# A change to a kernel

A Trainium2 kernel in Tile for eight cores. Each change is traced through the code before it is run; then its result is given, and at the end why.

## The inputs

From the reference program:

~~~python
kernel_name = 'mk_rec_standalone_d1_rec_r8_756f7b'
_drawn_inputs = setup_float32
def setup_float32(seed: int=0):
    np.random.seed(seed)
    _w = jnp.asarray
    def _rec_inputs():
        import jax
        import jax.numpy as jnp
        _rk = jax.random.key(0)
        r_x = -7.10856e-05 + 0.999911 * jax.random.normal(jax.random.fold_in(_rk, 1), (512, 512, 64), jnp.float32)
        return r_x
    r_x = _rec_inputs()
    def _L0_rec_setup():
        import jax, jax.numpy as jnp
        import numpy as np
        B, DIM, C = (256, 512, 64)
        INTER = DIM // 4
        EPS = 1e-05
        key = jax.random.key(0)
        ks = jax.random.split(key, 14)
        def n(k, shape, scale=0.05):
            return jax.random.normal(k, shape, dtype=jnp.float32) * scale
        return {'x': jax.random.normal(ks[0], (B, DIM, C), dtype=jnp.float32), 'W1': n(ks[1], (C, INTER, DIM)), 'b1': n(ks[2], (C, INTER)), 'g1': 1.0 + n(ks[3], (C, INTER)), 'be1': n(ks[4], (C, INTER)), 'm1': n(ks[5], (C, INTER)), 'v1': jax.random.uniform(ks[6], (C, INTER), dtype=jnp.float32, minval=0.5, maxval=1.5), 'W2': n(ks[7], (C, DIM, INTER)), 'b2': n(ks[8], (C, DIM)), 'g2': 1.0 + n(ks[9], (C, DIM)), 'be2': n(ks[10], (C, DIM)), 'm2': n(ks[11], (C, DIM)), 'v2': jax.random.uniform(ks[12], (C, DIM), dtype=jnp.float32, minval=0.5, maxval=1.5)}
    _L0_rec_all = _L0_rec_setup()
    _L0_rec_in = {k: v for k, v in _L0_rec_all.items() if k in ('W1', 'b1', 'g1', 'be1', 'm1', 'v1', 'W2', 'b2', 'g2', 'be2', 'm2', 'v2')}
    del _L0_rec_all
    return {'r_x': r_x, 'L0_rec_W1': _L0_rec_in['W1'], 'L0_rec_b1': _L0_rec_in['b1'], 'L0_rec_g1': _L0_rec_in['g1'], 'L0_rec_be1': _L0_rec_in['be1'], 'L0_rec_m1': _L0_rec_in['m1'], 'L0_rec_v1': _L0_rec_in['v1'], 'L0_rec_W2': _L0_rec_in['W2'], 'L0_rec_b2': _L0_rec_in['b2'], 'L0_rec_g2': _L0_rec_in['g2'], 'L0_rec_be2': _L0_rec_in['be2'], 'L0_rec_m2': _L0_rec_in['m2'], 'L0_rec_v2': _L0_rec_in['v2']}
def setup_float32(seed=0):
    import zlib
    import numpy as np
    out = dict(_drawn_inputs(seed))
    spreads = {}
    factors = {'L0_rec_b1': 5.659,
     'L0_rec_g1': 4.965,
     'L0_rec_be1': 5.899,
     'L0_rec_m1': 5.697,
     'L0_rec_g2': 200.0,
     'L0_rec_be2': 24.268,
     'L0_rec_v2': 21.836}
    for name, (base, spread) in spreads.items():
        noise = np.random.default_rng([zlib.crc32(name.encode()), seed]).standard_normal(out[name].shape)
        drawn = base * np.exp(spread * noise) if base else spread * noise
        out[name] = jnp.asarray(drawn.astype(out[name].dtype))
    for name, factor in factors.items():
        out[name] = (out[name] * factor).astype(out[name].dtype)
    return out
def setup_inputs():
    return {k: jnp.asarray(v).astype(jnp.bfloat16) for k, v in setup_float32(0).items()}
~~~

## The kernel

This version passes the check below.

~~~python
from contextlib import ExitStack
from concourse import bass, mybir
from concourse.kernels.custom_comms.operand import get_peer_info
from concourse.libnrt import ArmIdentity
from concourse.masks import make_identity
BF = mybir.dt.bfloat16
F32 = mybir.dt.float32
ACT = mybir.ActivationFunctionType
ALU = mybir.AluOpType
EPS = 1e-5
AXES = ("core_a", "core_b", "hbm")
def input_shard_spec():
    spec = {"r_x": (None, None, AXES)}
    for n in ("b1", "g1", "be1", "m1", "v1", "b2", "g2", "be2", "m2", "v2"):
        spec["L0_rec_" + n] = (AXES, None)
    return spec
def kernel(tc, ins, outs):
    nc = tc.nc
    ET = mybir.EngineType
    x = ins["r_x"]
    p = {k[len("L0_rec_"):]: v for k, v in ins.items() if k != "r_x"}
    out = outs[0]
    NC = 8
    NJ = 4
    NQ = 4
    NSLOT = 5
    NCH = NJ * NQ
    cuts = {0: (16, 16, 16, 16, 16, 16, 32), 1: (32, 32, 32, 32), 2: (32, 32, 32, 32)}
    pieces = [(k, sum(cuts.get(k, (64, 64))[:i]), n) for k in range(NCH) for i, n in enumerate(cuts.get(k, (64, 64)))]
    arms = [ArmIdentity(k, n=128) for k in range(128)]
    by_logical = {a.logical: a for a in arms}
    def credit_table():
        rows = []
        for a in arms:
            row, used = [], 0
            if a.logical % 8 == 0:
                for r in (4, 5, 6, 7, 1, 2, 3):
                    to = by_logical[a.logical + r]
                    free = get_peer_info(a.pa, to.pa).peer_dma_mask & ~used
                    bit = free & -free
                    used |= bit
                    row.append((int(to), bit.bit_length() - 1))
            rows.append(tuple(row))
        return tuple(rows)
    table = credit_table()
    with ExitStack() as es:
        const = es.enter_context(tc.tile_pool(name="const", bufs=1))
        raw = es.enter_context(tc.tile_pool(name="raw", bufs=3))
        work = es.enter_context(tc.tile_pool(name="work", bufs=2))
        ypool = es.enter_context(tc.tile_pool(name="ypool", bufs=2 * NJ))
        tp = es.enter_context(tc.psum_pool(name="tp", bufs=3))
        hp = es.enter_context(tc.psum_pool(name="hp", bufs=2))
        yp = es.enter_context(tc.psum_pool(name="yp", bufs=3))
        recv = [const.tile([128, 7, 128, 8], BF, name=f"recv{s}") for s in range(NSLOT)]
        xn = [raw.tile([128, 512, NC], BF, name="x0", tag="raw")]
        W1n = raw.tile([128, NC, 512], BF, name="W1n", tag="raw")
        W2n = const.tile([128, NQ, 4, 2, 128], BF, name="W2n")
        W2r = const.tile([128, 3, 4, 2, 128], BF, name="W2r")
        relay = const.tile([128, 4, 2, 128], BF, name="relay")
        relay1 = const.tile([64, 256], BF, name="relay1")
        obuf = [const.tile([128, 64, 64], BF, name=f"o{i}") for i in range(4)]
        W1r = obuf[3][:, 0:16, :].rearrange("p d c -> p (d c)").rearrange("p (c d) -> p c d", c=2)
        W2r0 = obuf[3][:, 16:32, :].rearrange("p d c -> p (d c)").rearrange("p (c e i) -> p c e i", c=4, e=2)
        relay2 = obuf[2][0:64, 0:8, :].rearrange("p d c -> p (d c)")
        prm = const.tile([40, 5, 128], BF, name="prm")
        ident = const.tile([128, 128], BF, name="ident")
        w1v = p["W1"][:, :, :].rearrange("c i d -> i c d")
        w2v = p["W2"][:, :, :].rearrange("(r cp c2) (q p e) i -> r cp p q c2 (e i)", cp=2, c2=4, q=NQ, e=2)
        def load_w1(c0, rank):
            nc.sync.dma_start(out=W1n[:, c0:c0 + 2, :], in_=w1v[:, bass.ds(rank * NC + c0, 2), :])
        def w1_eighth(rank):
            c, h = divmod(rank // 2, 2)
            return slice(rank % 2 * 64, rank % 2 * 64 + 64), c, slice(h * 256, h * 256 + 256)
        def load_relay1():
            for arm in tc.SwitchCoreId([ET.SP], n=128):
                rank = arm.logical % 8
                i, c, d = w1_eighth(rank)
                nc.sync.dma_start(out=relay1[:] if rank else W1r[i, c, d], in_=w1v[i, 6 + c, d])
        def w2_quarter(rank):
            cp, c = divmod(rank // 2, 2)
            return slice(cp * 64, cp * 64 + 64), slice(c * 2, c * 2 + 2)
        def load_middle():
            for arm in tc.SwitchCoreId([ET.SP], n=128):
                rank = arm.logical % 8
                if rank == 0:
                    load_w1(4, 0)
                    load_x1(0)
                else:
                    if rank % 2 == 1:
                        _, c = w2_quarter(rank)
                        nc.sync.dma_start(
                            out=relay2.rearrange("p (c x) -> p c x", c=2), in_=w2v[0, rank // 4, :, 0, c, :]
                        )
                    else:
                        nc.sync.dma_start(
                            out=relay[0:64, 0:2, :, :].rearrange("p c e i -> p c (e i)"),
                            in_=w2v[0, 0, :, rank // 2, 0:2, :],
                        )
                    load_w2(W2n[:, 0, :, :, :], rank, 0)
                    load_w1(4, rank)
                    load_w1(6, rank)
        def load_x1(i):
            d = slice(i * 128, i * 128 + 128)
            nc.sync.dma_start(out=xn[1][:, d, :], in_=x[128:256, d, :])
        def load_w2(to, rank, q):
            for cp in range(2):
                nc.sync.dma_start(
                    out=to[cp * 64:cp * 64 + 64, :, :, :].rearrange("p c e i -> p c (e i)"), in_=w2v[rank, cp, :, q, :, :]
                )
        def load_p(eng, nm, layer):
            n = ("v", "g", "b", "m", "be").index(nm)
            if layer == 1:
                eng.dma_start(out=prm[32:40, n, :], in_=p[nm + "1"][:, :])
            else:
                eng.dma_start(
                    out=prm[0:32, n, :], in_=p[nm + "2"][:, :].flatten().rearrange("(r e) -> r e", e=128)
                )
        identf = const.tile([40, 40], F32, name="identf")
        pick = const.tile([128, NC * NQ], BF, name="pick")
        epsc = const.tile([40, 1], F32, name="epsc")
        st = const.tile([40, 2, 128], F32, name="st")
        sq = const.tile([40, 128], F32, name="sq")
        tmp = const.tile([40, 128], F32, name="tmpf")
        rs = const.tile([40, 128], F32, name="rs")
        hilo = const.tile([128, 128], BF, name="hilo")
        stT = const.tile([128, 2, 8], F32, name="stT")
        s2T = const.tile([128, 4, NQ, 2], F32, name="s2T")
        W1T = const.tile([128, NC, 4, 128], BF, name="W1T")
        W2T = const.tile([128, NQ, NC, 128], BF, name="W2T")
        warm = const.tile([128, 128], BF, name="warm")
        def w1_pair(c0, engines="v"):
            t = tp.tile([128, 2, 4, 128], BF, name="w1t", tag="tp")
            for c in range(2):
                for k in range(4):
                    nc.tensor.transpose(t[:, c, k, :], W1n[:, c0 + c, k * 128:(k + 1) * 128], ident[:])
            n = 2 // len(engines)
            for i, e in enumerate(engines):
                a, b = i * n, i * n + n
                (nc.scalar.copy if e == "a" else nc.vector.tensor_copy)(W1T[:, c0 + a:c0 + b, :, :], t[:, a:b, :, :])
        def w2_scale(q):
            if q > 0:
                with tc.If(pid != 0):
                    scale(nc.vector, W2n[:, q, :, :, :], q)
                return
            with tc.If(pid == 0) as first:
                scale(nc.vector, W2r0, q)
            with first.Else():
                scale(nc.vector, W2n[:, q, :, :, :], q)
        def scale(eng, w, q):
            s2 = s2T[:, :, q, :, None].to_broadcast([128, 4, 2, 128])
            eng.tensor_tensor(W2n[:, q, :, :, :], w, s2, op=ALU.mult)
        def scale_last():
            for arm in tc.SwitchCoreId([ET.Pool], n=128):
                if arm.logical % 8 == 0:
                    for q in (2, 3):
                        scale(nc.gpsimd, W2r[:, q - 1, :, :, :], q)
        def w2_turn(q, between=None):
            t = tp.tile([128, 4, 2, 128], BF, name="w2t", tag="tp")
            for c in range(4):
                for e in range(2):
                    nc.tensor.transpose(t[:, c, e, :], W2n[:, q, c, e, :], ident[:])
            if between:
                between()
            nc.vector.tensor_copy(
                W2T[:, q, :, :].rearrange("i (cp c) (e p) -> i cp c e p", cp=2, e=2),
                t[:].rearrange("i c e (cp p) -> i cp c e p", cp=2),
            )
        def w2_turn_half(q, h):
            t = tp.tile([128, 4, 2, 2, 32], F32, name="w2h", tag="tp")
            cols = ident[:].rearrange("k (cp h p) -> k h cp p", cp=2, h=2)[:, h, :, :]
            for c in range(4):
                for e in range(2):
                    nc.tensor.matmul(t[:, c, e, :, :], W2n[:, q, c, e, :], cols, start=True, stop=True)
            for e in range(2):
                nc.vector.tensor_copy(
                    W2T[:, q, :, :].rearrange("i (cp c) (e h p) -> i e h cp c p", cp=2, e=2, h=2)[:, e, h, :, :, :],
                    t[:].rearrange("i c e cp p -> i e cp c p")[:, e, :, :, :],
                )
        def x_part(j, xT, c0, k0, copy=None, spare=False):
            pool, tag = (hp, "h") if spare else (tp, "tp")
            t = pool.tile([128, 4, 2, 128], BF, name="xt", tag=tag)
            for c in range(4):
                for k in range(2):
                    d = slice((k0 + k) * 128, (k0 + k + 1) * 128)
                    nc.tensor.transpose(t[:, c, k, :], xn[j][:, d, c0 + c], ident[:])
            (copy or nc.vector.tensor_copy)(xT[:, :, k0:k0 + 2, :], t[:])
        def hidden_mm(xT, c0):
            ph = hp.tile([128, 2, 128], F32, name="ph", tag="h")
            for c in range(2):
                for k in range(4):
                    nc.tensor.matmul(
                        ph[:, c, :], W1T[:, c0 + c, k, :], xT[:, c0 % 4 + c, k, :], start=(k == 0), stop=(k == 3)
                    )
            return ph
        def hidden_act(ph, hT, c0):
            for c in range(2):
                hidden_act_1(ph[:, c, :], hT, c0 + c)
        def hidden_act_1(h, hT, c, vector=False):
            t, sc = stT[:, 1, c:c + 1], stT[:, 0, c:c + 1]
            if vector:
                nc.vector.tensor_scalar(hT[:, c, :], h, sc, t, op0=ALU.mult, op1=ALU.add)
                nc.vector.tensor_scalar(hT[:, c, :], hT[:, c, :], 0.0, None, op0=ALU.max)
            else:
                nc.scalar.activation(hT[:, c, :], h, ACT.Relu, bias=t, scale=sc)
        def hidden_split(xT, hT, c0, banks, vector=()):
            for c, (pool, tag) in zip((c0, c0 + 1), banks):
                ph = pool.tile([128, 128], F32, name="phs", tag=tag)
                for k in range(4):
                    nc.tensor.matmul(ph[:], W1T[:, c, k, :], xT[:, c % 4, k, :], start=(k == 0), stop=(k == 3))
                hidden_act_1(ph[:], hT, c, vector=(c in vector))
        def second_bias(q, c0, n=4, d0=0, d1=128, pool=yp, tag="y"):
            py = pool.tile([128, n, 2, (d1 - d0) // 2], F32, name="py", tag=tag)
            t2 = hilo[:].rearrange("r (e p) -> r e p", e=2)[:, :, d0 // 2:d1 // 2]
            for c in range(n):
                row = (c0 + c) * NQ + q
                nc.tensor.matmul(
                    py[:, c, :, :], pick[:, row:row + 1].to_broadcast([128, 128]), t2, start=(c == 0), stop=False
                )
            return py
        def second_mm(py, hT, q, c0, n=4, d0=0, d1=128):
            for c in range(n):
                w = W2T[:, q, c0 + c, :].rearrange("i (e p) -> i e p", e=2)[:, :, d0 // 2:d1 // 2]
                nc.tensor.matmul(py[:, c, :, :], hT[:, c0 + c, :], w, start=False, stop=(c == n - 1))
        def second_act(py, y, q, c0, n=4, d0=0, d1=128, at=0):
            d = slice(q % 2 * 128 + d0, q % 2 * 128 + d1)
            nc.scalar.activation(
                y[:, d, c0:c0 + n].rearrange("b (p e) c -> b c e p", e=2),
                py[:, :, :, (d0 - at) // 2:(d1 - at) // 2], ACT.Sigmoid,
            )
        def second(hT, y, q):
            for c0 in (0, 4):
                py = second_bias(q, c0)
                second_mm(py, hT, q, c0)
                second_act(py, y, q, c0)
        for j in range(1, NJ):
            xn.append(raw.tile([128, 512, NC], BF, name=f"x{j}", tag="raw"))
        def load_rest():
            for arm in tc.SwitchCoreId([ET.SP], n=128):
                rank = arm.logical % 8
                if rank == 0:
                    for i in range(1, 4):
                        load_x1(i)
                    for j, n in ((2, 2), (3, 2)):
                        for i in range(n):
                            d = slice(i * 512 // n, (i + 1) * 512 // n)
                            nc.sync.dma_start(out=xn[j][:, d, :], in_=x[j * 128:(j + 1) * 128, d, :])
                else:
                    if rank % 2 == 0:
                        for cp, c in ((0, slice(2, 4)), (1, slice(0, 4))):
                            nc.sync.dma_start(
                                out=relay[cp * 64:cp * 64 + 64, c, :, :].rearrange("p c e i -> p c (e i)"),
                                in_=w2v[0, cp, :, rank // 2, c, :],
                            )
                    for q in range(1, NQ):
                        load_w2(W2n[:, q, :, :, :], rank, q)
        def load_x_slowly(j, i):
            def part(ap):
                return ap.rearrange("p (g i r) c -> p i g (r c)", i=4, r=16)[:, i]
            nc.gpsimd.dma_start(out=part(xn[j][:]), in_=part(x[j * 128:(j + 1) * 128, :, :]))
        ys = {}
        def new_y(j, h):
            ys[j, h] = ypool.tile([128, 256, NC], BF, name="y", tag="y")
            return ys[j, h]
        keys = sorted({(k % NSLOT, d0) for k, d0, _ in pieces})
        cc = es.enter_context(
            tc.collective(
                replica_groups=[list(range(8))], shared_outs=[r[:] for r in recv] + [W1r, W2r0, W2r[:]],
                sems=len(keys) + NSLOT + 4,
            )
        )
        got = {(k, d0): cc.sems[keys.index((k % NSLOT, d0))] for k, d0, _ in pieces}
        credits = cc.sems[len(keys):-4]
        relayed1, relayed2, relayed, told = cc.sems[-4:]
        def inc_total(arm, base):
            return sum(
                get_peer_info(by_logical[base + r].pa, arm.pa).peer_dma_mask.bit_count() for r in range(1, 8)
            )
        def send_w1():
            for arm in tc.SwitchCoreId([ET.Pool], n=128):
                rank = arm.logical % 8
                to = by_logical[arm.logical - rank].pa
                if rank == 0:
                    cc.wait_entry_barrier(synchronizes=[recv[0][:]])
                else:
                    cc.remote_dma(
                        W1r[w1_eighth(rank)], relay1[:], remote_sem=relayed1, pid=to.pnc, routing_id=to.rid,
                        dma_engine_mask=get_peer_info(arm.pa, to).peer_dma_mask, local_sem=told,
                    )
        def take_weights():
            for arm in tc.SwitchCoreId([ET.Pool], n=128):
                rank = arm.logical % 8
                to = by_logical[arm.logical - rank].pa
                if rank == 0:
                    cc.wait_entry_barrier(synchronizes=[recv[0][:]])
                    n = sum(get_peer_info(by_logical[arm.logical + r].pa, to).peer_dma_mask.bit_count() for r in range(1, 8))
                    cc.wait_inc(relayed1, n, acquire=[W1r])
                    nc.gpsimd.tensor_copy(W1n[:, 6:8, :], W1r)
                    n = sum(get_peer_info(by_logical[arm.logical + r].pa, to).peer_dma_mask.bit_count() for r in (1, 3, 5, 7))
                    cc.wait_inc(relayed2, n, acquire=[W2r0])
                elif rank % 2 == 1:
                    cc.remote_dma(
                        W2r0[w2_quarter(rank)].rearrange("p c e i -> p (c e i)"), relay2,
                        remote_sem=relayed2, pid=to.pnc, routing_id=to.rid,
                        dma_engine_mask=get_peer_info(arm.pa, to).peer_dma_mask, local_sem=told,
                    )
        def pass_w2_on():
            for arm in tc.SwitchCoreId([ET.Pool], n=128):
                rank = arm.logical % 8
                to = by_logical[arm.logical - rank].pa
                if rank == 0:
                    cc.wait_entry_barrier(synchronizes=[recv[0][:]])
                    n = sum(get_peer_info(by_logical[arm.logical + r].pa, to).peer_dma_mask.bit_count() for r in (2, 4, 6))
                    cc.wait_inc(relayed, n, acquire=[W2r[:]])
                    scale(nc.gpsimd, W2r[:, 0, :, :, :], 1)
                elif rank % 2 == 0:
                    cc.remote_dma(
                        W2r[:, rank // 2 - 1, :, :, :].rearrange("p c e i -> p (c e i)"),
                        relay[:].rearrange("p c e i -> p (c e i)"),
                        remote_sem=relayed, pid=to.pnc, routing_id=to.rid,
                        dma_engine_mask=get_peer_info(arm.pa, to).peer_dma_mask, local_sem=told,
                    )
        def send(k):
            for kk, d0, nd in pieces:
                if kk == k:
                    send_piece(k, d0, nd, loads.get((k, d0 + nd), ()))
        loads = {
            (3, 64): [(2, 0)], (3, 128): [(2, 1)], (4, 64): [(2, 2)], (4, 128): [(2, 3)],
            (6, 64): [(3, 0)], (6, 128): [(3, 1)], (7, 64): [(3, 2)], (7, 128): [(3, 3)],
        }
        def send_piece(k, d0, nd, loads):
            sem = got[k, d0]
            j, q = divmod(k, NQ)
            s = k % NSLOT
            for arm in tc.SwitchCoreId([ET.Pool], n=128):
                rank = arm.logical % 8
                base = arm.logical - rank
                if rank == 0:
                    if k == 0 and d0 == 0:
                        cc.wait_entry_barrier(synchronizes=[recv[0][:]])
                    if k >= NSLOT and d0 == 0:
                        cc.wait_inc(credits[s], 1, block_collective=True)
                    cc.wait_inc(sem, inc_total(arm, base), acquire=[recv[s][:, :, d0:d0 + nd, :]])
                else:
                    if k >= NSLOT and d0 == 0:
                        cc.wait_inc(credits[s], 1, acquire=[recv[s][:]], block_collective=True)
                    to = by_logical[base].pa
                    info = get_peer_info(arm.pa, to)
                    dy = q % 2 * 128 + d0
                    cc.remote_dma(
                        recv[s][:, rank - 1, d0:d0 + nd, :].rearrange("p d c -> p (d c)"),
                        ys[j, q // 2][:, dy:dy + nd, :].rearrange("p d c -> p (d c)"),
                        remote_sem=sem, pid=to.pnc, routing_id=to.rid,
                        dma_engine_mask=info.peer_dma_mask, local_sem=told,
                    )
                    if k == 1:
                        nc.gpsimd.memset(xn[1][0:1, 4 * d0:4 * d0 + 1, 0:1], 0.0)
                    for j2, i in loads:
                        load_x_slowly(j2, i)
        def assemble(k, between=()):
            for kk, d0, nd in pieces:
                if kk == k:
                    for d in range(d0, d0 + nd, 64):
                        if between and (nd >= 64 or d % 64):
                            next(between, None)
                        assemble_piece(k, d, min(nd, 64))
        def assemble_piece(k, d0, nd):
            j, q = divmod(k, NQ)
            s = k % NSLOT
            with tc.If(pid == 0) as first:
                dy = q % 2 * 128 + d0
                o = obuf[(2 * k + d0 // 64) % 4][:, d0 % 64:d0 % 64 + nd, :]
                nc.vector.tensor_copy(o[:, :, 0:8], ys[j, q // 2][:, dy:dy + nd, :])
                nc.vector.tensor_copy(
                    o[:, :, 8:64].rearrange("p d (r c) -> p r d c", c=8), recv[s][:, :, d0:d0 + nd, :]
                )
                dq = q * 128 + d0
                n = 2 if k in (8, 9, 10) else 1
                for h in range(n):
                    part = slice(h * nd // n, (h + 1) * nd // n)
                    nc.sync.dma_start(
                        out=out[j * 128:(j + 1) * 128, dq + part.start:dq + part.stop, :], in_=o[:, part, :]
                    )
            if (k, d0) in ((0, 64), (0, 96), (1, 0), (1, 32)):
                with first.Else():
                    d = slice(4 * (d0 + k * 128 - 64), 4 * (d0 + k * 128 - 32))
                    nc.sync.dma_start(out=xn[1][:, d, :], in_=x[128:256, d, :])
        def block(j):
            hT = work.tile([128, NC, 128], BF, name="hT", tag="hT")
            y = None
            for c0 in (0, 4):
                xT = work.tile([128, 4, 4, 128], BF, name="xT", tag="xT")
                x_part(j, xT, c0, 0)
                x_part(j, xT, c0, 2)
                for c in (c0, c0 + 2):
                    hidden_act(hidden_mm(xT, c), hT, c)
                yield
            for h in range(2):
                y = new_y(j, h)
                second(hT, y, 2 * h)
                second(hT, y, 2 * h + 1)
                yield
        xT = [work.tile([128, 4, 4, 128], BF, name="xT", tag="xT") for _ in range(2)]
        hT = work.tile([128, NC, 128], BF, name="hT", tag="hT")
        y0 = new_y(0, 0)
        with tc.manual_schedule():
            nc.sync.dma_start(out=xn[0][:, 0:128, :], in_=x[0:128, 0:128, :])
            load_p(nc.scalar, "v", 2)
            nc.sync.dma_start(out=xn[0][:, 128:256, :], in_=x[0:128, 128:256, :])
            load_p(nc.scalar, "v", 1)
            nc.sync.dma_start(out=xn[0][:, 256:512, :], in_=x[0:128, 256:512, :])
            nc.vector.memset(warm[:], 0.0)
            nc.vector.memset(epsc[:], EPS)
            pid = nc.partition_id(engines=[ET.SP, ET.DVE])
            nc.scalar.preload_act_table(ACT.Sqrt)
            make_identity(nc, ident[:])
            load_p(nc.scalar, "g", 2)
            load_w1(0, pid)
            load_p(nc.scalar, "g", 1)
            load_p(nc.scalar, "m", 1)
            load_relay1()
            load_w1(2, pid)
            for nm, layer in (("m", 2), ("b", 2), ("b", 1), ("be", 2), ("be", 1)):
                load_p(nc.gpsimd, nm, layer)
            load_middle()
            nc.vector.tensor_copy(identf[:], ident[0:40, 0:40])
            nc.vector.tensor_tensor(pick[:], ident[:, 0:32], ident[:, 32:64], op=ALU.add)
            nc.vector.memset(hilo[:], 0.0)
            wp = yp.tile([128, 128], F32, name="wp", tag="y")
            l1 = slice(32, 40)
            l2 = slice(0, 32)
            def warm_up(n):
                for _ in range(n):
                    nc.tensor.matmul(wp[:], warm[:], warm[:], start=True, stop=True)
            warm_up(32)
            nc.scalar.activation(sq[:], prm[:, 0, :], ACT.Sqrt, bias=epsc[:])
            nc.scalar.preload_act_table(ACT.Sigmoid)
            nc.vector.reciprocal(rs[:], sq[:])
            x_part(0, xT[0], 0, 0)
            nc.vector.tensor_tensor(st[:, 0, :], rs[:], prm[:, 1, :], op=ALU.mult)
            for l in (l2, l1):
                nc.gpsimd.tensor_tensor(tmp[l, :], prm[l, 2, :], prm[l, 3, :], op=ALU.subtract)
            for l in (l2, l1):
                nc.gpsimd.tensor_tensor(tmp[l, :], tmp[l, :], st[l, 0, :], op=ALU.mult)
            send_w1()
            for l in (l2, l1):
                nc.gpsimd.tensor_tensor(st[l, 1, :], tmp[l, :], prm[l, 4, :], op=ALU.add)
            x_part(0, xT[1], 4, 0, nc.scalar.copy, spare=True)
            x_part(0, xT[0], 0, 2)
            x_part(0, xT[1], 4, 2, nc.scalar.copy, spare=True)
            w1_pair(0)
            pst = yp.tile([128, 2, 32], F32, name="pst", tag="y")
            for e in range(2):
                for cp in range(2):
                    nc.tensor.transpose(pst[cp * 64:cp * 64 + 64, e, :], st[l2, 0, e::2], identf[l2, l2])
            for cp in range(2):
                pp = slice(cp * 64, cp * 64 + 64)
                nc.scalar.copy(
                    s2T[pp, :, :, :],
                    pst[pp, :, :].rearrange("p e (cp c2 q) -> p cp c2 q e", cp=2, q=NQ)[:, cp, :, :, :],
                )
            hi = hilo[0:32, :].rearrange("r (e p) -> r p e", e=2)
            lo = hilo[32:64, :].rearrange("r (e p) -> r p e", e=2)
            t2e = st[l2, 1, :].rearrange("r (p e) -> r p e", e=2)
            nc.vector.tensor_copy(hi, t2e)
            nc.vector.tensor_tensor(lo, t2e, hi, op=ALU.subtract)
            take_weights()
            w1_pair(2)
            w2_scale(0)
            ph = hidden_mm(xT[0], 0)
            pst1 = yp.tile([128, 2, 8], F32, name="pst1", tag="y")
            for n in range(2):
                nc.tensor.transpose(pst1[:, n, :], st[l1, n, :], identf[l1, l1])
            nc.scalar.copy(stT[:], pst1[:])
            hidden_act(ph, hT, 0)
            py = second_bias(0, 0, 4, 0, 64)
            py4 = second_bias(0, 4, 4, 0, 64)
            hidden_act(hidden_mm(xT[0], 2), hT, 2)
            w1_pair(4)
            w1_pair(6)
            w2_turn_half(0, 0)
            load_rest()
            hidden_split(xT[1], hT, 4, ((hp, "h"), (hp, "h")))
            pass_w2_on()
            hidden_split(xT[1], hT, 6, ((tp, "tp"), (yp, "y")), vector=(6,))
            second_mm(py, hT, 0, 0, 4, 0, 64)
            second_act(py, y0, 0, 0, 4, 0, 64)
            w2_turn_half(0, 1)
            second_mm(py4, hT, 0, 4, 4, 0, 64)
            second_act(py4, y0, 0, 4, 4, 0, 16)
            second_act(py4, y0, 0, 4, 4, 16, 32)
            second_act(py4, y0, 0, 4, 4, 32, 64)
            py = second_bias(0, 0, 8, 64, 128, tp, "tp")
            second_mm(py, hT, 0, 0, 8, 64, 128)
            second_act(py, y0, 0, 0, 8, 64, 128, at=64)
            send(0)
            scale_last()
            w2_scale(1)
            w2_turn(1, lambda: [assemble_piece(0, d, 16) for d in (0, 16, 32, 48)])
            second(hT, y0, 1)
            send(1)
            assemble_piece(0, 64, 16)
            assemble_piece(0, 80, 16)
            w2_scale(2)
            assemble_piece(0, 96, 32)
            assemble_piece(1, 0, 32)
            w2_turn(2)
            y1 = new_y(0, 1)
            second(hT, y1, 2)
            send(2)
            assemble_piece(1, 32, 32)
            w2_scale(3)
            assemble_piece(1, 64, 32)
            w2_turn(3)
            second(hT, y1, 3)
            send(3)
            assemble_piece(1, 96, 32)
            steps = block(1)
            signalled = 0
            for k in range(1, NCH):
                j = k // NQ
                if k % NQ == 0 and j + 1 < NJ:
                    steps = block(j + 1)
                if k >= NQ:
                    send(k)
                if k < NCH - NSLOT + 1:
                    s = (k - 1) % NSLOT
                    credit = cc.remote_sem_update_broadcast(
                        credits[s], signals=table, release=[recv[s][:]], local_sem=told
                    )
                    signalled += credit.ins.local_sem_inc()
                if k in (2, 3):
                    assemble(k, steps)
                elif k > 3:
                    assemble(k)
                    if j + 1 < NJ:
                        next(steps)
            for arm in tc.SwitchCoreId([ET.Pool], n=128):
                rank = arm.logical % 8
                done, sources = signalled, []
                if rank != 0:
                    mask = get_peer_info(arm.pa, by_logical[arm.logical - rank].pa).peer_dma_mask
                    done += mask.bit_count() * (len(pieces) + 2)
                    sources = [y[:] for y in ys.values()] + [relay[:], relay1[:], relay2]
                cc.wait_inc(told, done, acquire_for_writing=sources, block_collective=True)
~~~

## The check

Each version is built for the chip and then run in the instruction-level simulator with its race detector on. The run must end, and the outputs must be finite and agree with the reference within bounds. A version can fail by a data race, a semaphore race, a deadlock, NaN or inf, wrong values, a read of memory that it has not written, or a refusal by the build. The simulator fills memory that was never written with NaN and refuses most reads of bytes that still belong to an earlier tile. Tile gives a tile its slot at its first write; tiles of one tag take their slots in the order in which the code first writes them, while other ready work may be reordered; a deadlock over slots is found when the kernel is built. The race detector takes semaphore waits and drains, with what follows from them, as order. Queue order serves between TensorE's matmuls and transposes, except in the row-tile case below; on another engine it does not order a compute instruction's write after an earlier compute instruction's read, whatever the distance. It also counts as data races, when nothing orders them, two engines on one PSUM bank and 32-partition quadrant, reads included; two matmuls from different row tiles of one tiling mode into one bank and quadrant; and two Pool instructions in which different Q7 cores both read or both write the same 16 partitions, the cores being counted from each operand's start partition. A wait on an engine's compute instruction covers its earlier compute instructions. Most reads of SBUF or PSUM bytes last written under another tensor's name are refused, padding included.

## Change 1, to the kernel above

~~~diff
--- before.py
+++ after.py
@@ -57,25 +57,24 @@
         W2n = const.tile([128, NQ, 4, 2, 128], BF, name="W2n")
         W2r = const.tile([128, 3, 4, 2, 128], BF, name="W2r")
         relay = const.tile([128, 4, 2, 128], BF, name="relay")
-        relay1 = const.tile([64, 256], BF, name="relay1")
+        relay1 = const.tile([16, 3, 512], BF, name="relay1")
         obuf = [const.tile([128, 64, 64], BF, name=f"o{i}") for i in range(4)]
-        W1r = obuf[3][:, 0:16, :].rearrange("p d c -> p (d c)").rearrange("p (c d) -> p c d", c=2)
-        W2r0 = obuf[3][:, 16:32, :].rearrange("p d c -> p (d c)").rearrange("p (c e i) -> p c e i", c=4, e=2)
+        W1r = obuf[3][:, 0:24, :].rearrange("p d c -> p (d c)").rearrange("p (c d) -> p c d", c=3)
+        W2r0 = obuf[3][:, 24:40, :].rearrange("p d c -> p (d c)").rearrange("p (c e i) -> p c e i", c=4, e=2)
         relay2 = obuf[2][0:64, 0:8, :].rearrange("p d c -> p (d c)")
         prm = const.tile([40, 5, 128], BF, name="prm")
         ident = const.tile([128, 128], BF, name="ident")
         w1v = p["W1"][:, :, :].rearrange("c i d -> i c d")
         w2v = p["W2"][:, :, :].rearrange("(r cp c2) (q p e) i -> r cp p q c2 (e i)", cp=2, c2=4, q=NQ, e=2)
-        def load_w1(c0, rank):
-            nc.sync.dma_start(out=W1n[:, c0:c0 + 2, :], in_=w1v[:, bass.ds(rank * NC + c0, 2), :])
+        def load_w1(c0, rank, n=2):
+            nc.sync.dma_start(out=W1n[:, c0:c0 + n, :], in_=w1v[:, bass.ds(rank * NC + c0, n), :])
         def w1_eighth(rank):
-            c, h = divmod(rank // 2, 2)
-            return slice(rank % 2 * 64, rank % 2 * 64 + 64), c, slice(h * 256, h * 256 + 256)
+            return slice(rank * 16, rank * 16 + 16)
         def load_relay1():
             for arm in tc.SwitchCoreId([ET.SP], n=128):
                 rank = arm.logical % 8
-                i, c, d = w1_eighth(rank)
-                nc.sync.dma_start(out=relay1[:] if rank else W1r[i, c, d], in_=w1v[i, 6 + c, d])
+                i = w1_eighth(rank)
+                nc.sync.dma_start(out=relay1[:] if rank else W1r[i, :, :], in_=w1v[i, 5:8, :])
         def w2_quarter(rank):
             cp, c = divmod(rank // 2, 2)
             return slice(cp * 64, cp * 64 + 64), slice(c * 2, c * 2 + 2)
@@ -83,7 +82,7 @@
             for arm in tc.SwitchCoreId([ET.SP], n=128):
                 rank = arm.logical % 8
                 if rank == 0:
-                    load_w1(4, 0)
+                    load_w1(4, 0, 1)
                     load_x1(0)
                 else:
                     if rank % 2 == 1:
@@ -283,7 +282,7 @@
                     cc.wait_entry_barrier(synchronizes=[recv[0][:]])
                 else:
                     cc.remote_dma(
-                        W1r[w1_eighth(rank)], relay1[:], remote_sem=relayed1, pid=to.pnc, routing_id=to.rid,
+                        W1r[w1_eighth(rank)].rearrange("p c d -> p (c d)"), relay1[:].rearrange("p c d -> p (c d)"), remote_sem=relayed1, pid=to.pnc, routing_id=to.rid,
                         dma_engine_mask=get_peer_info(arm.pa, to).peer_dma_mask, local_sem=told,
                     )
         def take_weights():
@@ -294,7 +293,7 @@
                     cc.wait_entry_barrier(synchronizes=[recv[0][:]])
                     n = sum(get_peer_info(by_logical[arm.logical + r].pa, to).peer_dma_mask.bit_count() for r in range(1, 8))
                     cc.wait_inc(relayed1, n, acquire=[W1r])
-                    nc.gpsimd.tensor_copy(W1n[:, 6:8, :], W1r)
+                    nc.gpsimd.tensor_copy(W1n[:, 5:8, :], W1r)
                     n = sum(get_peer_info(by_logical[arm.logical + r].pa, to).peer_dma_mask.bit_count() for r in (1, 3, 5, 7))
                     cc.wait_inc(relayed2, n, acquire=[W2r0])
                 elif rank % 2 == 1:
~~~

### Trace

1. The hunks, in order.
   - `relay1` goes from `[64, 256]` to `[16, 3, 512]` in pool `const`.
   - `W1r` grows to rows 0:24 of `obuf[3]`, seen as `[128, 3, 512]`; `W2r0` moves to rows 24:40.
   - `load_w1` gains `n=2`; `w1_eighth` returns one slice of 16 partitions; `load_relay1` moves channels 5:8.
   - `load_middle` on rank 0 loads channel 4 only.
   - `send_w1` flattens both sides to `[16, 1536]`.
   - `take_weights` copies `W1r` into `W1n[:, 5:8, :]`.
   - No semaphore, pool tag or PSUM bank changes.

2. Views. `W1r` is 24 * 64 = 1536 = 3 * 512 elements. `W2r0` is 16 * 64 = 1024 = 4 * 2 * 128. Both splits are exact, and rows 0:24 and 24:40 do not meet.

3. Coverage of the relay. `slice(rank * 16, rank * 16 + 16)` gives 0:16 for rank 0, 48:64 for rank 3 and 112:128 for rank 7: all 128 partitions, once each. The source is `w1v[i, 5:8, :]`, channels 5 to 7 of rank 0's eight, shape `[16, 3, 512]`, equal to `relay1[:]` and to `W1r[i, :, :]`. Rank 0's own DMA writes partitions 0:16, disjoint from the remote writes.

4. Is every byte of rank 0's `W1n` written before `w1_pair` reads it? `load_w1(0, pid)` and `load_w1(2, pid)` give 0:4, `load_w1(4, 0, 1)` gives 4:5, and the Pool copy gives 5:8. `w1_pair(4)` now also reads a channel from Pool, but `take_weights()` is written before it, so the dependency is tracked. Other ranks still run `load_w1(4, rank)` and `load_w1(6, rank)` with n = 2. Coverage is complete.

5. Semaphore counts. Each rank from 1 to 7 still issues one `remote_dma` on `relayed1`, and the wait sums the mask bit counts for `range(1, 8)`. `told` expects `len(pieces) + 2` DMAs per sender: the pieces, one in `send_w1`, and one in `take_weights` (odd ranks) or `pass_w2_on` (even ranks). That is unchanged. A row of 16 partitions carries 3072 contiguous bytes, and 16 partitions divide over up to 16 engines when the engine count is a divisor of 16; how the mask splits them is not in the printed code.

6. Can the assembly overwrite `W2r0` too early? `obuf[3]` is used when `(2 * k + d0 // 64) % 4 == 3`, first at k = 1, d0 = 64. `assemble_piece(1, 64, 32)` writes rows 0:32 and `assemble_piece(1, 96, 32)` rows 32:64, so rows 32:40 of `W2r0` are overwritten by the later piece. The read is `scale(nc.vector, W2r0, q)` in `w2_scale(0)`. Its result `W2n[:, 0]` goes through the matmuls of `w2_turn_half`, whose copies on VectorE wait for TensorE, long before either piece. The Pool read of `W1r` is followed by the same tile's dependency tracking. That order holds.

7. Operand legality. The Pool copy is SBUF to SBUF in bf16, `[128, 3, 512]` on both sides, from partition 0. The remote DMA has two equal two-dimensional operands. Nothing here is illegal.

8. Does the larger `relay1` still fit? It needs 3 * 512 * 2 = 3072 bytes per partition against 512 before. Having only 16 partitions saves nothing, since the allocator reserves a tile's bytes on all 128. Growth is 2560 bytes, so the total is worth forming:
   - `recv`: 5 * 7 * 128 * 8 * 2 = 71680.
   - `raw`: 3 * 8192 = 24576; running 96256.
   - `W2n` 8192, `W2r` 6144, `relay` 2048; running 112640.
   - `relay1` 3072; running 115712.
   - `obuf`: 4 * 8192 = 32768; running 148480.
   - `prm` 1280, `ident` 256, `identf` 160, `pick` 64, `epsc` 4, padded to about 32; running 150272.
   - `st` 1024, `sq`, `tmp` and `rs` 512 each; running 152832.
   - `hilo` 256, `stT` 64, `s2T` 128, `warm` 256; running 153536.
   - `W1T` and `W2T`, 8192 each; running 169920.
   - `work`: 2 * 2048 for `hT` and 2 * 4096 for `xT`, 12288; running 182208.
   - `ypool`: 8 * 4096 = 32768; total 214976.

9. The limit. The Trainium skill's page "SBUF — State Buffer" gives 224 KiB active per partition on trn2, less 16 KiB for the DMA-descriptor scratch, about 208 KiB usable: 229376 - 16384 = 212992 bytes. The new total exceeds that by 1984 bytes. As a cross-check, the passing version sums to 214976 - 2560 = 212416, which fits with 576 bytes to spare; the sum therefore agrees with a kernel known to build. The scratch is in use here, because `load_p(nc.gpsimd, ...)` and `load_x_slowly` issue DMAs from Pool.

10. Could some tile counted above share space? Each `const` tile has its own name, so each takes a slot of its own. `raw` is counted as three slots although five tiles use the tag. `W1r`, `W2r0` and `relay2` are views of `obuf` and were counted as zero. All pools stay open in one `ExitStack` to the end, so none gives bytes back. Even with all padding dropped, the excess shrinks by only some tens of bytes and remains near 2 KiB.

11. Weighing. The data flow, counts and ordering close. The space does not: growth of 2560 bytes meets about 576 free bytes. This is found when the kernel is built, before any schedule matters. The remaining doubt is whether the allocator's limit is exactly the rounded 208 KiB figure. The forecast is a refusal by the build for lack of SBUF space.

Verdict before the run: the build refuses it (chance of passing: 6 in 100).

### Result

The version was refused by the build.

~~~text
ValueError: Not enough space for pool "ypool" with 32 kb per partition, max_allocated=0 in MemoryType.SB. There was 29.90625 kb per partition left
Pool allocated at kernel.py:63
~~~

## Trying a fix

Steps 8 and 9 found this: `ypool` needs 32 KiB, 29.90625 KiB are left, so 2144 bytes are missing, and `relay1` at `[16, 3, 512]` takes 3072. The relay needs bytes already reserved: `obuf[1]` is idle on the sending ranks, as `obuf[2]` is for `relay2`.

~~~diff
--- before.py
+++ after.py
@@ -58,8 +58,8 @@
         W2r = const.tile([128, 3, 4, 2, 128], BF, name="W2r")
         relay = const.tile([128, 4, 2, 128], BF, name="relay")
-        relay1 = const.tile([16, 3, 512], BF, name="relay1")
         obuf = [const.tile([128, 64, 64], BF, name=f"o{i}") for i in range(4)]
         W1r = obuf[3][:, 0:24, :].rearrange("p d c -> p (d c)").rearrange("p (c d) -> p c d", c=3)
         W2r0 = obuf[3][:, 24:40, :].rearrange("p d c -> p (d c)").rearrange("p (c e i) -> p c e i", c=4, e=2)
+        relay1 = obuf[1][0:16, 0:24, :].rearrange("p d c -> p (d c)").rearrange("p (c d) -> p c d", c=3)
         relay2 = obuf[2][0:64, 0:8, :].rearrange("p d c -> p (d c)")
         prm = const.tile([40, 5, 128], BF, name="prm")
~~~

Removing the tile returns 3072 bytes, so 33696 are left before `ypool`, 928 more than it needs. Ranks 1 to 7 fill and send the view; only rank 0 assembles into `obuf[1]`, first in `assemble_piece(0, 64, 16)`. The new risk is a tracked dependency from that assembly on the relay's send, or a fault elsewhere in the change that the space error hid. `relay2` already uses the same arrangement, so passing is likely. Chance of passing: 82 in 100.

The patched version was refused by the build.

~~~text
(Matmult: I-1131)Source Kernel "test_kernel:timed_kernel"File "kernel.py",line 453 [INTERNAL_ERROR] [NCC_IBIR151] PSUM partition on transpose matrix multiplication outputs must be 0, got partition 64 instead! - Please open a support ticket at https:/issues/new. You may also be able to obtain more information using the 'XLA_IR_DEBUG' and 'XLA_HLO_DEBUG' environment variables.
~~~

### A second try, on top of the first

The first fault is gone: no pool lacks space any more, and a refusal that it hid shows. The back end names line 453, which by count is `nc.tensor.transpose(pst[cp * 64:cp * 64 + 64, e, :], ...)`. At `cp` = 1 it writes PSUM partitions 64:128, the partition 64 of the message; by that message the output of this transpose must start at 0. The other transposes, `pst1` included, start there. Neither the change nor the first patch touched this line, and the message does not say why the earlier version was accepted with it. The repair chosen here fills both halves of `pst` without transpose mode. A plain matmul with `st[l2, 0, e::2]` stationary and `identf[l2, l2]` moving gives the same `[64, 32]` result, and its output may start at partition 64.

~~~diff
--- before.py
+++ after.py
@@ -451,5 +451,7 @@
             for e in range(2):
                 for cp in range(2):
-                    nc.tensor.transpose(pst[cp * 64:cp * 64 + 64, e, :], st[l2, 0, e::2], identf[l2, l2])
+                    nc.tensor.matmul(
+                        pst[cp * 64:cp * 64 + 64, e, :], st[l2, 0, e::2], identf[l2, l2], start=True, stop=True
+                    )
             for cp in range(2):
                 pp = slice(cp * 64, cp * 64 + 64)
~~~

The plain matmul computes `st.T` times identity over 32 rows, so shapes, bank and dependencies stay as they were, and no transpose output starts at 64. `start=True` clears only bits, and nothing accumulates in `pst`, so the earlier column set survives. All four share one row tile. The risks are fp32 rounding, small beside the bf16 weights being scaled, and a further fault in the relay that neither build reached. Chance of passing: 80 in 100.

The patched version passed the check.

The last run confirms that the space fits and that this build accepts `pst` with a plain matmul; the patched version was not run on a chip. The patch cures both refusals and keeps the change whole. It gives up a separate buffer for `relay1`, and transpose mode for `pst`. Rows 0:24 of `obuf[0]` have the size for the relay too, but no run tried them. No run tested the `pst` edit without the view.

## Why change 1 failed

The rule is that an SBUF tile's free-dimension bytes are reserved on all 128 partitions, so 16 partitions instead of 64 save nothing. It comes from the allocator. Before the change `relay1` took 512 bytes, and `ypool` fitted with 416 to spare.

The second refusal has its own rule, from the back end's message: for these fp32 transposes the output in PSUM must start at partition 0. The halves of `pst` for `cp` = 1 broke it; the plain matmul used here is not held to it. The line is the same in the first kernel, which passed, and no run shows why it was accepted there.

On a chip. The build refuses this version, so no program exists and nothing reaches a chip.

The trace in hindsight. Steps 8 and 9 decided it, by adding up the pools and comparing with the usable size. Against the message, two figures in step 9 are wrong by 160 bytes. 1984 is the printed sum less 212992, but the real shortfall is 32768 - 30624 = 2144. "576 bytes to spare" should be 2560 - 2144 = 416; step 11 repeats 576. The addition of the printed tiles recounts to 214976, so the missing 160 bytes lie outside the printed tiles, in padding that the sum left out, or in the limit, and no run shows which. The result narrows the open doubt of step 11: the room for the printed tiles is 182208 + 30624 = 212832 bytes, 160 under 208 KiB.

Step 5 left the split over the engine mask to unprinted lines. The patched version passed with the same `[16, 1536]` sends, so the check accepts them. Step 7 weighed only the changed operands; the `pst` transposes, refused in the second build, lie outside the change.

To carry over. When a change widens a tile's free dimensions, even while cutting its partitions, count the free bytes on every partition and add up all open pools against the usable SBUF, allowing for a few hundred bytes that the printed tiles do not show.
